# A change to a kernel

A Trainium2 kernel in raw Bass. Each change is traced through the code before it is run; then its result is given, and at the end why.

## The inputs

The reference program's inputs, by name, type and shape:

~~~text
x: float32 [4, 512, 256]
ctx_1024: float32 [4, 512, 256]
g_xattn: float32 [1]
g_ffn: float32 [1]
L0_xattn_Wq: float32 [256, 256]
L0_xattn_bq: float32 [256]
L0_xattn_Wk: float32 [256, 256]
L0_xattn_bk: float32 [256]
L0_xattn_Wv: float32 [256, 256]
L0_xattn_bv: float32 [256]
L0_xattn_Wo: float32 [256, 256]
L0_xattn_bo: float32 [256]
L0_ffn_w_router: float32 [256, 8]
L0_ffn_fc1_w: float32 [8, 256, 512]
L0_ffn_fc2_w: float32 [8, 256, 256]
L0_ffn_gate_w: float32 [256, 512]
L0_ffn_up_w: float32 [256, 512]
L0_ffn_down_w: float32 [512, 256]
~~~

## The kernel

This version passes the check below. Parts that the changes do not touch are left out, as marked.

~~~python
from contextlib import ExitStack
import concourse.bass as bass
from concourse import mybir
P = 128
ALU = mybir.AluOpType
ACT = mybir.ActivationFunctionType
AX = mybir.AxisListType
F32 = mybir.dt.float32
F32R = mybir.dt.float32r
U32 = mybir.dt.uint32
I32 = mybir.dt.int32
def flamingo_layer(nc, x, ctxT, g_xattn, g_ffn, WqT, bq, WkT, bk, WvT, bv, WoT, bo,
                   w_router, fc1_w, fc2_w, gate_w, up_w, down_w, out):
    B, S, D = x.shape
    H = 16
    DK = D // H
    T = B * S
    NT = T // P
    TB = S // P
    DC = D // P
# ... lines 21 to 25 left out
    G = 4
    NG = H // G
# ... lines 28 to 38 left out
    UR = 32
# ... lines 40 to 59 left out
    token_y = nc.dram_tensor("token_y", (2 * T + SLOTS * P, D), F32, kind="Internal").ap()
    with ExitStack() as stack:
        def sb(name, shape, dt=F32):
            return stack.enter_context(nc.sbuf_tensor(name, shape, dt))
        def sem(name):
            return stack.enter_context(nc.semaphore(name))
        def sems(name, n):
            return [sem(f"{name}{i}") for i in range(n)]
        ident = sb("ident", [P, P])
        before = sb("before", [P, P])
        ones = sb("ones", [P, P])
        W = {n: sb(f"w_{n}", [P, DC, D]) for n in "qkvo"}
# ... lines 72 to 75 left out
        wdown = sb("wdown", [P, IC, D])
        fc2 = sb("fc2", [P, IE // P, E, D])
# ... lines 78 to 80 left out
        bv_wide = sb("bv_wide", [P, DC, P])
        bo_row = sb("bo_row", [P, D])
        tg_bo = sb("tg_bo", [P, D])
        gates = sb("gates", [P, 2])
        tg = sb("tg", [P, 2])
        X = sb("X", [P, NT, D])
# ... lines 87 to 96 left out
        R2 = sb("R2", [P, 8192])
        R3 = sb("R3", [P, 8192])
        R4 = sb("R4", [P, NT * VROW + 1024])
        PS = stack.enter_context(nc.psum_tensor("PS", [P, 8, 512], F32))
        fc1 = R3[:, :].rearrange("p (c e n) -> p c e n", c=DC, e=E)
        XN = R2[:, 0:2048].rearrange("p (s t d) -> p s t d", s=2, t=TB)
        XNT = R2[:, 2048:4096].rearrange("p (s c n) -> p s c n", s=2, c=DC)
        CT = R2[:, 4096:6144].rearrange("p (s c n) -> p s c n", s=2, c=DC)
        QP = R3[:, 4096:8192].rearrange("p (j a n) -> p j a n", j=4, a=2)
        QS = [QK[:, 1024 * g:1024 * (g + 1)].rearrange("p (h n) -> p h n", h=2) for g in range(NG)]
        KST = [QK[:, 4096 + 1024 * g:4096 + 1024 * (g + 1)].rearrange("p (h n) -> p h n", h=2) for g in range(NG)]
# ... lines 108 to 110 left out
        OT = [R4[:, NT * VROW + 512 * i:NT * VROW + 512 * (i + 1)] for i in range(2)]
        nmax = sb("nmax", [P, 2, G * TB])
        nmax_parts = sb("nmax_parts", [P, 2, 2, G * TB])
        mparts = sb("mparts", [2 * G * TB, 2, P])
# ... lines 115 to 117 left out
        SCALES = W["v"][:, :, :].rearrange("p c d -> p (c d)")
        CTX = CH[:, :, :].rearrange("p t d -> p (t d)")[:, 24:24 + TURNED // 2 * S].rearrange("p (n s) -> p n s", s=S)
        LAST = W["k"][:, :, :].rearrange("p c d -> p (c d)").rearrange("p (q w) -> p q w", q=TB)
# ... lines 121 to 123 left out
        HS = R1[:, 4096:8192].rearrange("p (s c n) -> p s c n", s=2, c=IC)
        XG = R4[:, 3072:3072 + UN * DT].rearrange("p (s d) -> p s d", s=UN)
        XGT = R4[:, 768:1536].rearrange("p (s d) -> p s d", s=UN)
        HE = R4[:, 1536:2304].rearrange("p (s d) -> p s d", s=UN)
        HET = R4[:, 2304:3072].rearrange("p (s d) -> p s d", s=UN)
# ... lines 129 to 174 left out
        w_in = {n: sem(f"w_in_{n}") for n in ("q", "k", "v", "o", "router", "shared", "fc1", "fc2", "bias", "small")}
        x_in = sems("x_in", B)
        ct_in = sems("ct_in", 2)
        const_ready, consts, units_io = sem("const_ready"), sem("consts"), sem("units_io")
        fu1_dve, fu1_act, fu2_dve, fu2_act = (sem(n) for n in ("fu1_dve", "fu1_act", "fu2_dve", "fu2_act"))
        scaled = sem("scaled")
        ln_stats, ln_mv, ln_ve, ln_rstd = sem("ln_stats"), sem("ln_mv"), sem("ln_ve"), sem("ln_rstd")
# ... lines 182 to 188 stand in the diff
        va_ones = sem("va_ones")
        ld_group = sems("ld_group", NG)
        kones = sem("kones")
        smax_done, max_ready = sems("smax_done", 2), sem("max_ready")
        high_max, split_ready, mt_done, m_ready = sem("high_max"), sem("split_ready"), sem("mt_done"), sem("m_ready")
        m_in = sems("m_in", 2)
        summed = sem("summed")
        st_done, exp_done, pv_done, sums_out = sems("st_done", 2), sem("exp_done"), sem("pv_done"), sem("sums_out")
        ot_t, rden_ready, ctx_ready = sem("ot_t"), sem("rden_ready"), sem("ctx_ready")
        ctx_in, den_in, scale_out = sems("ctx_in", 2), sems("den_in", 2), sems("scale_out", 2)
        scale_ready, scale_in, ctx_scaled = sem("scale_ready"), sems("scale_in", 2), sem("ctx_scaled")
        ct_t, wo_done, x1_ready = (sem(n) for n in ("ct_t", "wo_done", "x1_ready"))
        ctt_ready, h2t_ready = sems("ctt_ready", DC), sems("h2t_ready", DC)
        wr_zero, lt_done, lt_ready = sem("wr_zero"), sem("lt_done"), sem("lt_ready")
        tg_bo_ready, x_biased = sem("tg_bo_ready"), sem("x_biased")
        h2_ready, h2_t, lg_done, lg_ready = (sem(n) for n in ("h2_ready", "h2_t", "lg_done", "lg_ready"))
        dve_route, chosen, ranked, placed = sem("dve_route"), sem("chosen"), sem("ranked"), sem("placed")
        counted, table_ready, gap_ready, exp_sc = sem("counted"), sem("table_ready"), sem("gap_ready"), sem("exp_sc")
        tokens_in, token_of, dest_ready, combined = (sem(n) for n in ("tokens_in", "token_of", "dest_ready", "combined"))
        zero_ready, zero_out, padded, scattered = sem("zero_ready"), sem("zero_out"), sem("padded"), sem("scattered")
        gu_done, silu_ready, hs_ready, down_done, base_ready = (sem(n) for n in ("gu_done", "silu_ready", "hs_ready", "down_done", "base_ready"))
        xg_in = sems("xg_in", UN)
        xg_t, xgt_ready, h1_done, se_ready, he_ready, he1 = (sem(n) for n in ("xg_t", "xgt_ready", "h1_done", "se_ready", "he_ready", "he1"))
        he_t, het_ready, y_done, y_ready = (sem(n) for n in ("he_t", "het_ready", "y_done", "y_ready"))
        y_out = sems("y_out", UN)
        ga_in = sems("ga_in", B)
        tile_ready, out_done = sem("tile_ready"), sem("out_done")
# ... lines 216 to 221 left out
        def rows_in(j):
            return sum(16 * UP if mixed(i) else 16 for i in range(j % UN, j + 1, UN))
        def table_column(j):
            return WHOLE + MIXED_AT.index(j) if mixed(j) else WHOLE_AT.index(j)
        def units(m):
# ... lines 227 to 234 stand in the diff
            qt, r = m // 2, m % 2
            return i, (h, r, qt), 2 * TB * r + TB * h + qt
        def maxima(tiles):
# ... lines 238 to 244 stand in the diff
            if n:
                TURNS.append(("sums", n - 1))
# ... lines 247 to 253 stand in the diff
        BE = B - 2
        COMBINED = ((0, 0, 0, 8), (2, 2, 2, 2))
        TAIL = TB * GROUPS - 6
        WARM = 16
        USERS = [("wo", 0, 0), ("wo", 0, 1), ("wo", 1, 0), ("wo", 1, 1), ("h2_t", 0, 0), ("h2_t", 0, 1), ("wo", 2, 0),
# ... lines 259 to 262 left out
        def bank(kind, b, part=0):
            return 4 + USERS.index((kind, b, part)) % 3
# ... lines 265 to 270 left out
        def down_bank(b, t):
            return 6 + t // 2 if b < B - 1 else 4 + t
# ... lines 273 to 288 stand in the diff
        def times(i):
            return 16 * (i // 2 + 1)
        @block.sync
        def _(sp):
            sp.dma_start(CT[:, 0, :, :], ctxT[:, 0:S].rearrange("(c p) n -> p c n", p=P)).then_inc(ct_in[0], 16)
            sp.dma_start(W["k"][:, :, :], WkT.rearrange("(c p) n -> p c n", p=P)).then_inc(w_in["k"], 16)
            sp.dma_start(W["q"][:, :, :], WqT.rearrange("(c p) n -> p c n", p=P)).then_inc(w_in["q"], 16)
            sp.dma_start(CT[:, 1, :, :], ctxT[:, S:2 * S].rearrange("(c p) n -> p c n", p=P)).then_inc(ct_in[1], 16)
# ... lines 297 to 300 left out
            sp.dma_start(bv_col[:, :], bv.rearrange("(c p) -> p c", p=P), allow_slow_non_contiguous=True)\
              .then_inc(w_in["small"], 16)
            for t_, src in ((gates[:, 0:1], g_xattn), (gates[:, 1:2], g_ffn), (bo_row[:, :], bo)):
                sp.dma_start(t_, src.partition_broadcast(P)).then_inc(w_in["small"], 16)
            sp.dma_start(W["o"][:, :, :], WoT.rearrange("(c p) n -> p c n", p=P)).then_inc(w_in["o"], 16)
            def store_parts(b):
                for j in range(4):
                    dst = k_scr if j < 2 else q_scr
                    sp.wait_ge(low_ready, 4 * b + j + 1)
                    sp.dma_start(dst[b, :, (j % 2) * P:(j % 2 + 1) * P, :].rearrange("a p n -> p a n"), QP[:, j, :, :])\
# ... lines 311 to 314 left out
            def load_group(i, pieces=range(UNIT)):
                b, g = divmod(i, NG)
                if i >= NG:
                    for r in range(2):
                        sp.wait_ge(st_done[r], G // 2 * TB * (i - NG + 1))
                else:
                    sp.wait_ge(kones, g + 1)
                rows = slice(g * G * DK, (g + 1) * G * DK)
                for piece in pieces:
                    t, r = divmod(piece, 2)
                    at = slice(HALF * r + t * DK, HALF * r + (t + 1) * DK)
                    sp.dma_start(QS[g][at, :, :].bitcast(F32),
                                 q_scr[b, Q_PART[t], rows, :].rearrange("(h r d) n -> r d h n", r=2, d=DK)[r])\
                      .then_inc(ld_group[g], 16)
                    sp.dma_start(KST[g][at, :, :].bitcast(F32),
                                 k_scr[b, K_PART[t], rows, :].rearrange("(h r d) n -> r d h n", r=2, d=DK)[r])\
                      .then_inc(ld_group[g], 16)
            def load_max(i):
                sp.wait_ge(m_ready, i + 1)
                for part in range(2):
                    sp.dma_start(QS[i % NG][KS + part:P:HALF, :, :].bitcast(F32).rearrange("p h n -> p (h n)"),
                                 mparts[G * TB * part:G * TB * (part + 1), i % 2, :]).then_inc(m_in[i % 2], 16)
            def load_sums(i):
                sp.wait_ge(summed, (TB - 1) * (i + 1))
                sp.dma_start(DENS[:, i % 2, :], OT[i % 2][DK:P:P // G, :].rearrange("j (q n) -> j q n", n=G * TB)).then_inc(den_in[i % 2], 16)
# ... lines 340 to 342 left out
            def load_scale(i):
                sp.wait_ge(scale_out[i % 2], times(i))
                if i == 0:
                    sp.wait_ge(v_done, 2 * B)
                wait(sp, ctx_scaled, i // 2)
                sp.dma_start(SCALES[64 * (i % 2):64 * (i % 2 + 1), :],
                             r_scr[i].unsqueeze(1).to_broadcast([G, DK, S])).then_inc(scale_in[i % 2], 16)
            def load_expert(e):
                e = slice(e, e + 1)
                for c in range(DC):
                    sp.dma_start(fc1[:, c, e, :], fc1_w[e, c * P:(c + 1) * P, :].rearrange("e p n -> p e n"))\
                      .then_inc(w_in["fc1"], 16)
                for c in range(IE // P):
                    sp.dma_start(fc2[:, c, e, :], fc2_w[e, c * P:(c + 1) * P, :].rearrange("e p n -> p e n"))\
                      .then_inc(w_in["fc2"], 16)
            EXPERTS_AT = {GROUPS - NG: (0,), GROUPS - 2: (1, 2)}
# ... lines 359 to 368 left out
            for i in range(GROUPS):
                if i and (i + 3) % NG == 0 and i + 3 < GROUPS:
                    parts_stored((i + 3) // NG)
# ... lines 372 to 383 left out
                if i == GROUPS - NG + 1:
                    for t_, src in ((wgate, gate_w), (wup, up_w), (wdown, down_w)):
                        sp.dma_start(t_[:, :, :], src.rearrange("(c p) n -> p c n", p=P)).then_inc(w_in["shared"], 16)
                    sp.wait_ge(wr_zero, 1)
                    sp.dma_start(wr[:, :, 0:E], w_router.rearrange("(c p) n -> p c n", p=P)).then_inc(w_in["router"], 16)
# ... lines 389 to 404 left out
            def rows_at(register, count, last):
                return bass.ds(sp.snap(register, min_val=0, max_val=last - count), count)
# ... lines 407 to 455 left out
        def _(pool):
# ... lines 457 to 460 left out
            nc.gpsimd.memset(ZERO[:, 0:D], 0.0).then_inc(zero_ready, 1)
            nc.gpsimd.memset(ZERO[:, D:D + 1], 16.0 * T).then_inc(zero_ready, 1)
            nc.gpsimd.memset(ZERO[:, D + 1:DT], -1.0).then_inc(zero_ready, 1)
# ... lines 464 to 489 left out
            for g in range(NG):
# ... lines 491 to 494 left out
            def split_max(i):
                pool.wait_ge(max_ready, maxima(G * TB * (i + 1)))
                if i >= 2:
                    pool.wait_ge(mt_done, i - 1)
                nc.gpsimd.tensor_copy(nmax_parts[:, i % 2, 0, :].bitcast(F32R), nmax[:, i % 2, :]).then_inc(high_max, 1)
                pool.wait_ge(high_max, i + 1)
                nc.gpsimd.tensor_tensor(nmax_parts[:, i % 2, 1, :], nmax[:, i % 2, :], nmax_parts[:, i % 2, 0, :],
                                        ALU.subtract).then_inc(split_ready, 1)
            pool.wait_ge(kones, NG)
            pool.wait_ge(w_in["small"], 64)
# ... lines 505 to 514 stand in the diff
                nc.gpsimd.tensor_tensor(rstd[:, sl], var_eps[:, sl], minus_half[:, sl], ALU.pow).then_inc(ln_rstd, 1)
                pool.wait_ge(wo_done, 2 * (b + 1))
                nc.gpsimd.iota(CH[:, sl, D], [[2 * P, TB]], base=2 * P * TB * b, channel_multiplier=2,
# ... lines 518 to 537 left out
            pool.wait_ge(units_io, 2 + UP)
            nc.gpsimd.iota(unit_io[:, 0, :], [[1, UP * MIXED]], base=0, channel_multiplier=0,
                           allow_small_or_imprecise_dtypes=True).then_inc(units_io, 1)
# ... lines 541 to 546 stand in the diff
                for t in tiles:
                    nc.gpsimd.tensor_tensor(X[:, t, :], X[:, t, :], tg_bo[:, :], ALU.add).then_inc(x_biased, 1)
            bias_x(range(4))
            split_max(1)
            def pack_out(i):
                pool.wait_ge(summed, (TB - 1) * (i + 1))
                for j in range(G):
                    at = G * DK * (i % 2) + DK * j
                    pool.dma_start(CTX[at:at + DK, i // 2, :], OT[i % 2][P // G * j:P // G * j + DK, :]).then_inc(ctx_in[i % 2], 16)
# ... lines 556 to 559 left out
            for i in range(TURNED):
# ... lines 561 to 564 left out
                split_max(i + 2)
# ... lines 566 to 592 left out
        @block.scalar
        def _(act):
            act.dma_start(W["v"][:, :, :], WvT.rearrange("(c p) n -> p c n", p=P)).then_inc(w_in["v"], 16)
# ... lines 596 to 609 stand in the diff
            act.wait_ge(scaled, 2)
            act.wait_ge(w_in["q"], 16)
            for c in range(DC):
                nc.scalar.activation(W["q"][:, c, :], W["q"][:, c, :], ACT.Copy, scale=0.25).then_inc(wq_scaled, 1)
            def xnt_copy(b):
                if b >= 2:
                    act.wait_ge(qk_done, 4 * (b - 1))
                for c in range(DC):
                    act.wait_ge(xt_done, 2 * b + c + 1)
                    nc.scalar.copy(XNT[:, b % 2, c, :], PS[:, c, :]).then_inc(xnt_ready, 1)
            def bias_of(j):
                return bias_sc[:, 1 - j // 2, j % 2:j % 2 + 1]
            def first_part(b, j):
                act.wait_ge(qk_done, 4 * b + j + 1)
                if b:
# ... lines 625 to 649 stand in the diff
                if b == B - 1:
                    max_rows(0)
                first_part(b, 3)
# ... lines 653 to 661 stand in the diff
                if kt == 0 and 2 <= i < TURNED + 2:
                    act.wait_ge(ctx_in[i % 2], G * times(i - 2))
                    act.wait_ge(den_in[i % 2], times(i - 2))
                if kt and i:
                    act.wait_ge(summed, (TB - 1) * (i - 1) + kt)
                nc.scalar.copy(PART[kt - 1] if kt else OT[i % 2], PS[:, ring_bank("sums", n), :]).then_inc(sums_out, 1)
            def h2t_first(b):
                act.wait_ge(h2_t, 2 * b + 1)
                nc.scalar.copy(H2T[:, 0, b * S:(b + 1) * S], PS[:, bank("h2_t", b, 0), :]).then_inc(h2t_ready[0], 1)
            for i in range(GROUPS):
                for kt in range(TB):
                    for j in range(G):
# ... lines 674 to 679 stand in the diff
                            h2t_first(n // 2 - 1)
                        if j == 2 and kt == 2 and i + 1 < GROUPS:
                            max_rows(i + 1)
# ... lines 683 to 704 left out
            nc.scalar.copy(XGT[:, 0, :], PS[:, 0, 0:D]).then_inc(xgt_ready, 1)
            def hidden_copy(j, u):
                act.wait_ge(he_t, j + 1)
                nc.scalar.copy(HET[:, u, :], PS[:, 4, 0:IE]).then_inc(het_ready, 1)
# ... lines 709 to 711 left out
            def unit_first(m, c):
# ... lines 713 to 717 left out
                for r, g in zip(fu_act, (2, 3)):
                    nc.scalar.copy(FU1[:, g, c:c + 1, :], fc1[:, c, unit_expert(r), :]).then_inc(fu1_act, 1)
            def unit_second(m):
                act.wait_ge(y_done, MIXED_AT[m] - UN + 1)
                for r, g in zip(fu_act, (2, 3)):
                    for c in range(IE // P):
                        nc.scalar.copy(FU2[:, g, c:c + 1, :], fc2[:, c, unit_expert(r), :]).then_inc(fu2_act, 1)
            for j in range(SLOTS):
# ... lines 726 to 729 left out
                if j + 1 < SLOTS:
                    act.wait_ge(xg_t, j + 2)
                    nc.scalar.copy(XGT[:, (u + 1) % UN, :], PS[:, 0, 0:D]).then_inc(xgt_ready, 1)
# ... lines 733 to 745 left out
        def _(dve):
# ... lines 747 to 755 left out
            def normalise(b, n0, dst, ready):
                dve.wait_ge(ln_rstd, n0 + b + 1)
                for t in range(TB):
                    tt = b * TB + t
                    nc.vector.tensor_scalar(dst(t), X[:, tt, :], mv[:, tt, 0:1], rstd[:, tt:tt + 1],
                                            ALU.subtract, ALU.mult).then_inc(ready, 1)
            def one_max(n):
                i, _, at = max_tile(n)
                dve.wait_ge(smax_done[n % 2], n // 2 + 1)
                nc.vector.tensor_reduce(nmax[:, i % 2, at:at + 1], PS[:, smax_bank(n), :], AX.X,
                                        ALU.max, negate=True).then_inc(max_ready, 1)
            early = iter(range(EARLY))
            def early_max(count):
                for _ in range(count):
                    one_max(next(early))
            def two_max(n):
# ... lines 772 to 774 left out
                nc.vector.tensor_reduce(nmax[:, i % 2, at:G * TB:G * TB // 2], PS[:, smax_bank(n):smax_bank(n) + 2, :], AX.X,
                                        ALU.max, negate=True).then_inc(max_ready, 1)
            def rest(b, j):
                dve.wait_ge(high_ready, 4 * b + j + 1)
                nc.vector.scalar_tensor_tensor(out=QP[:, j, 1, :], in0=PS[:, qk_bank(b, j), :],
                                               scalar=bias_sc[:, 1 - j // 2, j % 2:j % 2 + 1], in1=QP[:, j, 0, :],
                                               op0=ALU.add, op1=ALU.subtract).then_inc(low_ready, 1)
# ... lines 782 to 791 left out
            dve.wait_ge(scaled, 2)
            rest(0, 0)
            normalise_x(1)
            rest(0, 1)
            statistics_x(2)
            rest(0, 2)
            rest(0, 3)
            normalise_x(2)
            rest(1, 0)
            statistics_x(3)
            rest(1, 1)
            rest(1, 2)
# ... lines 804 to 815 stand in the diff
                    dve.wait_ge(scale_out[i % 2], times(i - 2))
                nc.vector.reciprocal(SCALE[:, i % 2, :], DENS[:, i % 2, :]).then_inc(scale_ready, 1)
            def denominators(i):
# ... lines 819 to 822 left out
                nc.vector.reciprocal(rden[:, i % 2, :, :], o[:, :, :, DK]).then_inc(rden_ready, 1)
            def head_out(i):
                dve.wait_ge(rden_ready, i - TURNED + 1)
                o = PS[:, 7, :].rearrange("p (q h w) -> p q h w", q=TB, h=G)
                nc.vector.tensor_tensor(
                    LAST[:, :, (i - TURNED) * G * DK:(i - TURNED + 1) * G * DK].rearrange("p q (h w) -> p q h w", h=G),
                    o[:, :, :, 0:DK], rden[:, i % 2, :, :].unsqueeze(3).to_broadcast([P, TB, G, DK]),
                    ALU.mult).then_inc(ctx_ready, 1)
            def bias_row():
                dve.wait_ge(bo_scaled, 1)
                dve.wait_ge(bvo_done, 1)
                nc.vector.scalar_tensor_tensor(out=tg_bo[:, :], in0=PS[:, 3, 0:D], scalar=tg[:, 0:1], in1=tg_bo[:, :],
                                               op0=ALU.mult, op1=ALU.add).then_inc(tg_bo_ready, 1)
# ... lines 836 to 838 left out
            def residual(b, halves=(0, 1)):
                dve.wait_ge(x_biased, TB * (b + 1))
                for h in halves:
                    dve.wait_ge(wo_done, 2 * b + h + 1)
                    tt = slice(b * TB + 2 * h, b * TB + 2 * h + 2)
                    nc.vector.scalar_tensor_tensor(out=X[:, tt, :], in0=PS[:, bank("wo", b, h), :].rearrange("p (t d) -> p t d", t=2),
                                                   scalar=tg[:, 0:1], in1=X[:, tt, :], op0=ALU.mult, op1=ALU.add)\
# ... lines 846 to 871 left out
            def shared_out(b, h):
                dve.wait_ge(down_done, 2 * b + h + 1)
                tt = slice(b * TB + 2 * h, b * TB + 2 * h + 2)
                nc.vector.scalar_tensor_tensor(out=X[:, tt, :], in0=PS[:, 6 + h, :].rearrange("p (t d) -> p t d", t=2),
                                               scalar=tg[:, 1:2], in1=X[:, tt, :], op0=ALU.mult, op1=ALU.add)\
                    .then_inc(base_ready, 1)
            def shared_tile(t):
                dve.wait_ge(down_done, 2 * (B - 1) + t + 1)
                nc.vector.scalar_tensor_tensor(out=X[:, NT - TB + t, :], in0=PS[:, down_bank(B - 1, t), 0:D],
                                               scalar=tg[:, 1:2], in1=X[:, NT - TB + t, :], op0=ALU.mult, op1=ALU.add)\
# ... lines 882 to 892 left out
            def choose(b):
# ... lines 894 to 899 left out
                step(nc.vector.tensor_copy(CH[:, sl, D + 1], ixf[:, sl, 0]))
# ... lines 901 to 944 left out
            def tabulate_units():
# ... lines 946 to 950 left out
                many([nc.vector.tensor_reduce(un[:, 1, :], rest_gt[:, :, :], AX.X, ALU.add),
                      nc.vector.tensor_copy(taken[:, 0:1], capped[:, 0:1]),
                      nc.vector.tensor_tensor(taken[:, 1:E], capped[:, 1:E], capped[:, 0:E - 1], ALU.subtract)])
# ... lines 954 to 957 left out
                many([nc.vector.tensor_scalar(hop[:, 1, :], un[0:1, 0, :], -float(UR), float(CAP), ALU.mult, ALU.add),
                      nc.vector.tensor_tensor(hop[:, 2, :], taken[0:1, 1:E + 1], taken[0:1, 0:E], ALU.subtract)])
# ... lines 960 to 973 left out
            def tail(n):
# ... lines 975 to 991 left out
                if n == 5:
                    place(0)
# ... lines 994 to 1001 stand in the diff
                    for h in range(2):
                        if t is not None:
# ... lines 1004 to 1036 left out
            nc.vector.tensor_tensor(sc[:, 0, :], mx8[:, :, 1], mx8[:, :, 0], ALU.subtract).then_inc(gap_ready, 1)
# ... lines 1038 to 1045 left out
            def scales():
# ... lines 1047 to 1050 left out
                step(nc.vector.tensor_scalar(scg[:, 0, :], sc[:, 3, :], tg[:, 1:2], None, ALU.mult))
                step(nc.vector.tensor_scalar(scg[:, 1, :], sc[:, 0, :], tg[:, 1:2], None, ALU.mult))
            def slot_result(j):
# ... lines 1054 to 1056 left out
                nc.vector.tensor_copy(YE[:, u, :], PS[:, 5 + u, 0:D]).then_inc(y_ready, 1)
            def destination(j):
                u = j % UN
                dve.wait_ge(xg_in[u], rows_in(j))
                nc.vector.scalar_tensor_tensor(out=destf[:, j:j + 1], in0=XG[:, u, D + 1:DT], scalar=eidf[:, table_column(j):table_column(j) + 1],
                                               in1=XG[:, u, D:D + 1], op0=ALU.not_equal, op1=ALU.add).then_inc(token_of, 1)
# ... lines 1063 to 1126 left out
        def _(pe):
            mm = nc.tensor.matmul
            pe.wait_ge(consts, 1)
            for _ in range(WARM):
                mm(PS[:, 7, 0:P], ones[:, :], ones[:, :], start=True, stop=True)
            pe.wait_ge(consts, 3)
            def rows_transpose(b):
                for c in range(DC):
                    pe.wait_ge(xn_ready, TB * (b + 1))
                    if b:
                        pe.wait_ge(xnt_ready, 2 * b)
                    pe.wait_ge(va_ready, 2 * b if b == B - 1 else 1)
                    for t in range(TB):
                        last = nc.tensor.transpose(PS[:, c, t * P:(t + 1) * P], XN[:, b % 2, t, c * P:(c + 1) * P], ident[:, :])
                    last.then_inc(xt_done, 1)
            def scores_for_max(n):
                i, (h, r, qt), _ = max_tile(n)
                b, g = divmod(i, NG)
                if n % (G * TB) == 0:
                    pe.wait_ge(ld_group[g], 16 * 2 * UNIT * (b + 1))
                at = slice(HALF * r, HALF * r + KS)
                if n == 0:
# ... lines 1149 to 1162 stand in the diff
            def turn_free(*name):
                if TURN_OF[name] < 4:
                    return
                kind, n, *j = TURNS[TURN_OF[name] - 4]
                if kind == "score":
# ... lines 1168 to 1180 stand in the diff
                for _ in range(count):
                    scores_for_max(next(early))
# ... lines 1183 to 1210 stand in the diff
                    pe.wait_ge(wq_scaled, DC)
                w, src = (W["k"], CT) if j < 2 else (W["q"], XNT)
                for c in range(DC):
                    last = mm(PS[:, qk_bank(b, j), :], w[:, c, (j % 2) * P:(j % 2 + 1) * P], src[:, b % 2, c, :],
                              start=(c == 0), stop=(c == DC - 1))
                last.then_inc(qk_done, 1)
# ... lines 1217 to 1222 stand in the diff
            chunk(0, 1)
            value_rows(1, 0, (0,))
            rows_transpose(0)
            value_rows(1, 0, (1,))
            chunk(0, 2)
            chunk(0, 3)
# ... lines 1229 to 1235 stand in the diff
                chunk(b, 1)
# ... lines 1237 to 1249 stand in the diff
                              start=True, stop=True, tile_position=(0, 32 * j))
                last.then_inc(pv_done, 1)
            def out_transpose(i):
                pe.wait_ge(summed, (TB - 1) * (i + 1))
                pe.wait_ge(max_ready, maxima(G * TB * GROUPS))
                wait(pe, ctx_ready, i - TURNED)
                for qt in range(TB):
                    last = nc.tensor.transpose(PS[:, 7, qt * P:(qt + 1) * P], OT[i % 2][:, qt * P:(qt + 1) * P], ident[:, :])
                last.then_inc(ot_t, 1)
            def bank_free(kind, b, part=0):
                n = USERS.index((kind, b, part))
                if n < 3:
                    pe.wait_ge(max_ready, maxima(G * TB * GROUPS))
                    return
                kind, b, part = USERS[n - 3]
                if kind == "ctx_t":
                    pe.wait_ge(ctt_ready[part], 1)
                if kind == "wo":
                    pe.wait_ge(x1_ready, 2 * b + part + 1)
                if kind == "h2_t":
                    pe.wait_ge(h2t_ready[part], b + 1)
                if kind == "router":
                    pe.wait_ge(lg_ready, b + 1)
                if kind == "rank":
                    pe.wait_ge(placed, b + 1)
            def last_transpose():
                pe.wait_ge(ctx_ready, GROUPS - TURNED)
                bank_free("ctx_t", B - 1, 1)
                for t in range(TB):
                    last = nc.tensor.transpose(PS[:, bank("ctx_t", B - 1, 1), t * P:(t + 1) * P], LAST[:, t, :], ident[:, :])
                last.then_inc(ct_t, 1)
            def out_projection(b, halves=(0, 1)):
                pe.wait_ge(w_in["o"], 16)
# ... lines 1283 to 1285 left out
                for h in halves:
                    bank_free("wo", b, h)
                    for t in range(2):
                        for c in range(DC):
                            last = mm(PS[:, bank("wo", b, h), t * D:(t + 1) * D],
                                      ctt(b, c)[:, (2 * h + t) * P:(2 * h + t + 1) * P],
                                      W["o"][:, c, :], start=(c == 0), stop=(c == DC - 1))
                    last.then_inc(wo_done, 1)
            def h2_transpose(b):
                pe.wait_ge(h2_ready, TB * (b + 1))
                for c in range(DC):
                    bank_free("h2_t", b, c)
                    for t in range(TB):
                        last = nc.tensor.transpose(PS[:, bank("h2_t", b, c), t * P:(t + 1) * P],
                                                   CH[:, b * TB + t, c * P:(c + 1) * P], ident[:, :])
                    last.then_inc(h2_t, 1)
            def router(b):
                pe.wait_ge(w_in["router"], 16)
# ... lines 1304 to 1306 left out
                for t in range(TB):
                    for c in range(DC):
                        last = mm(PS[32 * t:32 * (t + 1), bank("router", b), 0:P], wr[:, c, :],
                                  H2T[:, c, b * S + t * P:b * S + (t + 1) * P],
                                  start=(c == 0), stop=(c == DC - 1), tile_position=(0, 32 * t))
                last.then_inc(lt_done, 1)
# ... lines 1313 to 1315 left out
            def rank(b):
                sl = slice(b * TB, (b + 1) * TB)
                at = PS[:, bank("rank", b), 0:TB * E]
                pe.wait_ge(chosen, b + 1)
# ... lines 1320 to 1332 stand in the diff
                if n == 1:
                    out_projection(1, (0,))
# ... lines 1335 to 1342 left out
                    out_projection(2, (1,))
                    h2_transpose(1)
# ... lines 1345 to 1352 stand in the diff
                pe.wait_ge(m_in[i % 2], 32 * (i // 2 + 1))
                if i < NG:
# ... lines 1355 to 1364 stand in the diff
                    mm(PS[:, ring_bank("score", TB * i + kt, j), :], KST[g][at, h, kt * P:(kt + 1) * P], QS[g][at, h, :],
                       start=True, stop=True).then_inc(st_done[r], 1)
                for kt in range(TB):
                    s = smax_schedule(i, kt)
                    mx = [lambda n=TB * s + qt: scores_for_max(n) for qt in range(TB)] if s is not None else \
                        [lambda: None] * TB
                    scores(kt, 0)
# ... lines 1372 to 1377 stand in the diff
                    mx[2]()
                    mx[3]()
# ... lines 1380 to 1388 left out
            def gate_or_up(b, c, k):
                n = IC * b + c
                if k == 0:
                    if n == 0:
                        pe.wait_ge(w_in["shared"], 48)
# ... lines 1394 to 1403 left out
                for d in range(DC):
                    last = mm(PS[:, gu_bank(n, k), :], w[:, d, c * P:(c + 1) * P], H2T[:, d, b * S:(b + 1) * S],
                              start=(d == 0), stop=(d == DC - 1))
                if k == 1:
                    last.then_inc(gu_done, 1)
# ... lines 1409 to 1411 left out
            def down_part(b, c, t):
# ... lines 1413 to 1415 left out
                last = mm(PS[:, down_bank(b, t), half * D:(half + 1) * D], HS[:, b % 2, c, t * P:(t + 1) * P],
                          wdown[:, c, :], start=(c == 0 and half == 0), stop=(c == IC - 1), skip_group_check=True)
                if c == IC - 1 and (t % 2 or b == B - 1):
                    last.then_inc(down_done, 1)
# ... lines 1420 to 1427 left out
            def count():
                pe.wait_ge(placed, B)
                bank_free("count", 0)
                mm(PS[:, bank("count", 0), 0:E], ones[:, :], PRE[:, NT, :], start=True, stop=True).then_inc(counted, 1)
# ... lines 1432 to 1461 left out
            pe.wait_ge(w_in["fc1"], 16 * DC * E)
            pe.wait_ge(w_in["fc2"], 16 * (IE // P) * E)
# ... lines 1464 to 1472 left out
            def transpose_rows(j):
# ... lines 1474 to 1476 left out
                for c in range(DC):
                    last = nc.tensor.transpose(PS[:, 0, c * P:(c + 1) * P], XG[:, u, c * P:(c + 1) * P], ident[:, :])
                last.then_inc(xg_t, 1)
            def transpose_hidden(j):
# ... lines 1481 to 1483 left out
                for c in range(IE // P):
                    last = nc.tensor.transpose(PS[:, 4, c * P:(c + 1) * P], HE[:, u, c * P:(c + 1) * P], ident[:, :])
                last.then_inc(he_t, 1)
            def first_product(j):
# ... lines 1488 to 1490 left out
                if mixed(j):
# ... lines 1492 to 1494 left out
                    for c in range(DC):
                        for g in range(UP):
                            last = mm(PS[UR * g:UR * (g + 1), 1 + u, :], XGT[:, u, c * P + UR * g:c * P + UR * (g + 1)],
                                      FU1[:, g, c, :], start=(c == 0), stop=(c == DC - 1), tile_position=(0, UR * g))
                else:
                    e = expert_of(expert1[u])
                    for c in range(DC):
                        last = mm(PS[:, 1 + u, :], XGT[:, u, c * P:(c + 1) * P], fc1[:, c, e, :],
                                  start=(c == 0), stop=(c == DC - 1))
                last.then_inc(h1_done, 1)
            def second_product(j):
# ... lines 1506 to 1508 left out
                if mixed(j):
# ... lines 1510 to 1512 left out
                    for c in range(IE // P):
                        for g in range(UP):
                            last = mm(PS[UR * g:UR * (g + 1), 5 + u, 0:D], HET[:, u, c * P + UR * g:c * P + UR * (g + 1)],
                                      FU2[:, g, c, :], start=(c == 0), stop=(c == IE // P - 1), tile_position=(0, UR * g))
                else:
                    e = expert_of(expert2[u])
                    for c in range(IE // P):
                        last = mm(PS[:, 5 + u, 0:D], HET[:, u, c * P:(c + 1) * P], fc2[:, c, e, :],
                                  start=(c == 0), stop=(c == IE // P - 1))
                last.then_inc(y_done, 1)
# ... lines 1523 to 1560 left out
def kernel(**inputs):
# ... lines 1562 to 1565 left out
    B, S, D = a['x'].shape
# ... lines 1567 to 1577 left out
    for name, v in zip(_INS, laid):
        v = _np.ascontiguousarray(v)
        arrays[f"in_{name}_dram"] = v
        args.append(nc.dram_tensor(f"in_{name}_dram", v.shape, mybir.dt.from_np(v.dtype), kind="ExternalInput").ap())
    args.append(nc.dram_tensor("out_dram", (B, S, D), F32, kind="ExternalOutput").ap())
# ... lines 1583 to 1585 left out
~~~

## The check

Each version is built for the chip and then run in the instruction-level simulator with its race detector on. The run must end, and the outputs must be finite and agree with the reference within bounds. A version can fail by a data race, a semaphore race, a deadlock, NaN or inf, wrong values, a read of memory that it has not written, or a refusal by the build. The simulator fills memory that was never written with NaN and refuses most reads of bytes that still belong to an earlier tile. The race detector takes semaphore waits and drains, with what follows from them, as order. Queue order serves between TensorE's matmuls and transposes, except in the row-tile case below; on another engine it does not order a compute instruction's write after an earlier compute instruction's read, whatever the distance. It also counts as data races, when nothing orders them, two engines on one PSUM bank and 32-partition quadrant, reads included; two matmuls from different row tiles of one tiling mode into one bank and quadrant; and two Pool instructions in which different Q7 cores both read or both write the same 16 partitions, the cores being counted from each operand's start partition. A wait on an engine's compute instruction covers its earlier compute instructions. Most reads of SBUF or PSUM bytes last written under another tensor's name are refused, padding included.

## Change 1, to the kernel above

~~~diff
--- before.py
+++ after.py
@@ -182,7 +182,7 @@
         xn_ready, xt_done, xnt_ready = sem("xn_ready"), sem("xt_done"), sem("xnt_ready")
         qk_done, v_done = sem("qk_done"), sem("v_done")
         wq_scaled = sem("wq_scaled")
-        high_ready, low_ready = sem("high_ready"), sem("low_ready")
+        high_ready, low_ready, full_ready = sem("high_ready"), sem("low_ready"), sem("full_ready")
         qp_out = sems("qp_out", 4)
         va_ready = sem("va_ready")
         bv_ready, bvo_done, bo_scaled = sem("bv_ready"), sem("bvo_done"), sem("bo_scaled")
@@ -227,8 +227,7 @@
             return range(UP * m, UP * (m + 1))
         STEPS = GROUPS * TB
         EARLY = 7 * G
-        EARLY_V = ((0, 0, 0, 0), (0, 0, 0, 0), (0, 0, 0, 0), (1, 1, 2, 2))
-        EARLY_J = ((0, 0, 0, 0), (0, 0, 0, 0), (2, 2, 2, 2), (2, 2, 4, 4))
+        EARLY_J = ((0, 0, 0, 0), (0, 0, 0, 0), (2, 2, 2, 2), (4, 4, 4, 4))
         def max_tile(n):
             i, m = divmod(n, G * TB)
             h, m = divmod(m, 2 * TB)
@@ -238,7 +237,10 @@
             return min(tiles, EARLY) + max(tiles - EARLY, 0) // 2
         TURNS = []
         for n in range(STEPS):
-            TURNS += [("score", n, 0), ("score", n, 1), ("score", n, 2)]
+            TURNS += [("score", n, 0), ("score", n, 1)]
+            if n < 2:
+                TURNS.append(("v", n))
+            TURNS.append(("score", n, 2))
             if n % TB == 2 and n // TB + 1 < GROUPS:
                 TURNS.append(("max", n // TB + 1))
             TURNS.append(("score", n, 3))
@@ -247,7 +249,7 @@
         TURNS.append(("sums", STEPS - 1))
         TURN_OF = {name: turn for turn, name in enumerate(TURNS)}
         def ring_bank(*name):
-            return TURN_OF[name] % 4
+            return (TURN_OF[name] + 2) % 4
         def smax_schedule(i, kt):
             s = 4 * i + EARLY // TB + kt
             return s if s < GROUPS * G else None
@@ -273,16 +275,14 @@
         def qk_bank(b, j):
             return 2 + j if b < B - 1 or j < 2 else j - 2
         def smax_bank(n):
-            if n < 7:
+            if n < 2 * TB:
                 return (7, 6)[n % 2]
-            if n < 14:
-                return (7, 1)[n % 2]
-            return (6, 4, 5)[n % 3] if n < EARLY else 4 + (n - EARLY) % 4
+            return (7, 6, 4, 5)[n % 4] if n < EARLY else 4 + (n - EARLY + 2) % 4
         def max_user(n):
             users = [m for m in range(n) if smax_bank(m) == smax_bank(n)]
             return maxima(users[-1] + 1 if users[-1] < EARLY else users[-1] + 2 - users[-1] % 2) if users else 0
         def v_bank(b, h):
-            return ((0, 6), (6, 7), (6, 0), (6, 0))[b][h]
+            return ((0, 6), (6, 7), (6, 0))[b][h]
         def ctt(b, c):
             n = DC * b + c
             return CTX[:, n, :] if n < TURNED // 2 else CTT
@@ -505,10 +505,13 @@
             for c in range(DC):
                 nc.gpsimd.tensor_scalar(bv_wide[:, c, :], ones[:, :], bv_col[:, c:c + 1], None, ALU.mult).then_inc(bv_ready, 1)
             pool.wait_ge(bv_ready, DC)
-            split_max(0)
             pool.wait_ge(scaled, 3)
             nc.gpsimd.tensor_scalar(tg_bo[:, :], bo_row[:, :], tg[:, 0:1], None, ALU.mult).then_inc(bo_scaled, 1)
             pool.wait_ge(bo_scaled, 1)
+            def rest_of_parts(b, j):
+                pool.wait_ge(full_ready, 4 * (b - 2) + j + 1)
+                pool.wait_ge(low_ready, 4 * b + j)
+                nc.gpsimd.tensor_tensor(QP[:, j, 1, :], QP[:, j, 1, :], QP[:, j, 0, :], ALU.subtract).then_inc(low_ready, 1)
             def rstd_second(b):
                 pool.wait_ge(ln_ve, B + b + 1)
                 sl = slice(b * TB, (b + 1) * TB)
@@ -541,6 +544,11 @@
             nc.gpsimd.iota(unit_io[:, 1, :], [[UR, UP * MIXED]], base=0, channel_multiplier=0,
                            allow_small_or_imprecise_dtypes=True).then_inc(units_io, 1)
             pool.wait_ge(units_io, 4 + UP)
+            for b in (2, 3):
+                for j in range(4):
+                    if b == 3 and j == 2:
+                        split_max(0)
+                    rest_of_parts(b, j)
             pool.wait_ge(xn_ready, NT)
             pool.wait_ge(tg_bo_ready, 1)
             def bias_x(tiles):
@@ -596,14 +604,14 @@
             act.dma_start(X[:, 0:TB, :], x[0].rearrange("(t p) d -> p t d", p=P)).then_inc(x_in[0], 16)
             for t_, src in ((bias_qk[:, 0, :], bq), (bias_qk[:, 1, :], bk)):
                 act.dma_start(t_, src).then_inc(w_in["bias"], 16)
-            def v_copy(b, h):
+            def v_copy(b, at_bank, h):
                 act.wait_ge(v_done, 2 * b + h + 1)
                 at = slice(b * TB + 2 * h, b * TB + 2 * h + 2)
                 nc.scalar.copy(VA[:, at, 0:H * VS].rearrange("p t (h w) -> p t h w", w=VS)[:, :, :, 0:DK],
-                               PS[:, v_bank(b, h), :].rearrange("p (t h w) -> p t h w", t=2, w=DK)).then_inc(va_ready, 1)
+                               at_bank.rearrange("p (t h w) -> p t h w", t=2, w=DK)).then_inc(va_ready, 1)
             act.wait_ge(va_ones, 1)
-            v_copy(0, 0)
-            v_copy(0, 1)
+            v_copy(0, PS[:, v_bank(0, 0), :], 0)
+            v_copy(0, PS[:, v_bank(0, 1), :], 1)
             act.wait_ge(w_in["bias"], 32)
             nc.scalar.activation(bias_sc[:, 0, :], bias_qk[:, 0, :], ACT.Copy, scale=0.25).then_inc(scaled, 1)
             nc.scalar.activation(bias_sc[:, 1, :], bias_qk[:, 1, :], ACT.Copy).then_inc(scaled, 1)
@@ -625,25 +633,30 @@
                     act.wait_ge(qp_out[j], 16 * b)
                 nc.scalar.activation(QP[:, j, 0, :].bitcast(F32R), PS[:, qk_bank(b, j), :], ACT.Identity, bias=bias_of(j),
                                      scale=1.0).then_inc(high_ready, 1)
+                if b >= 2:
+                    nc.scalar.activation(QP[:, j, 1, :], PS[:, qk_bank(b, j), :], ACT.Identity, bias=bias_of(j),
+                                         scale=1.0).then_inc(full_ready, 1)
             def max_rows(i):
                 act.wait_ge(mt_done, i + 1)
                 if i >= 2:
                     act.wait_ge(m_in[i % 2], 32 * (i // 2))
-                nc.scalar.copy(mparts[:, i % 2, :], PS[0:2 * G * TB, ring_bank("max", i) if i else 7, 0:P]).then_inc(m_ready, 1)
+                nc.scalar.copy(mparts[:, i % 2, :], PS[0:2 * G * TB, ring_bank("max", i) if i else 2, 0:P]).then_inc(m_ready, 1)
             def load_context(b):
                 act.wait_ge(v_done, 2 * (b - 1))
                 act.dma_start(CT[:, b % 2, :, :], ctxT[:, b * S:(b + 1) * S].rearrange("(c p) n -> p c n", p=P)).then_inc(ct_in[b % 2], 16)
             for b in range(B):
-                if b > 1:
+                if b == 2:
                     for h in range(2):
-                        v_copy(b, h)
+                        v_copy(b, PS[:, v_bank(b, h), :], h)
+                    act.wait_ge(w_in["small"], 64)
+                    nc.scalar.activation(tg[:, :], gates[:, :], ACT.Tanh).then_inc(scaled, 1)
                 first_part(b, 0)
                 first_part(b, 1)
                 if b + 2 < B:
                     load_context(b + 2)
                 if b == 0:
                     xnt_copy(0)
-                    v_copy(1, 0)
+                    v_copy(1, PS[:, v_bank(1, 0), :], 0)
                 if 0 < b < B - 1:
                     xnt_copy(b + 1)
                 first_part(b, 2)
@@ -653,9 +666,7 @@
                 if b == 0:
                     xnt_copy(1)
                 if b == 0:
-                    v_copy(1, 1)
-            act.wait_ge(w_in["small"], 64)
-            nc.scalar.activation(tg[:, :], gates[:, :], ACT.Tanh).then_inc(scaled, 1)
+                    v_copy(1, PS[:, v_bank(1, 1), :], 1)
             def sums_copy(n):
                 i, kt = divmod(n, TB)
                 act.wait_ge(pv_done, n + 1)
@@ -674,6 +685,10 @@
                         act.wait_ge(st_done[j % 2], G // 2 * (TB * i + kt) + j // 2 + 1)
                         if i:
                             act.wait_ge(pv_done, TB * (i - 1) + kt + 1)
+                        if i == 0 and kt == 2 and j == 2:
+                            act.wait_ge(v_done, 2 * B)
+                        if i == 0 and kt < 2 and j == 2:
+                            v_copy(B - 1, PS[:, ring_bank("v", kt), :], kt)
                         nc.scalar.activation(PT[:, kt, j, :], PS[:, ring_bank("score", TB * i + kt, j), :], ACT.Exp).then_inc(exp_done, 1)
                         n = TB * i + kt - TAIL
                         if j == 3 and n in (2, 4):
@@ -804,12 +819,8 @@
             rest(1, 3)
             normalise_x(3)
             for b in (2, 3):
-                for t in range(TB):
-                    early_max(EARLY_V[b][t])
                 for j in range(4):
                     early_max(EARLY_J[b][j])
-                    rest(b, j)
-            early_max(EARLY - sum(map(sum, EARLY_V + EARLY_J)))
             def scale_of(i):
                 dve.wait_ge(den_in[i % 2], times(i))
                 if i >= 2:
@@ -994,8 +1005,9 @@
                     statistics(2)
             def normalised(b):
                 normalise(b, B, lambda t: CH[:, b * TB + t, 0:D], h2_ready)
+            bias_row()
+            early_max(EARLY - sum(map(sum, EARLY_J)))
             dve.wait_ge(consts, 9)
-            bias_row()
             for i in range(GROUPS):
                 for kt in range(TB):
                     t = smax_schedule(i, kt)
@@ -1149,14 +1161,8 @@
                     pe.wait_ge(va_ready, 4)
                 if n == 1:
                     pe.wait_ge(va_ready, 5)
-                if n == 7:
-                    pe.wait_ge(xnt_ready, 2 * B)
-                if n == 14:
-                    pe.wait_ge(low_ready, 4 * (B - 1))
-                if n == 15:
-                    pe.wait_ge(va_ready, 7)
-                if n == EARLY + 3:
-                    pe.wait_ge(m_ready, 1)
+                if n == 10:
+                    pe.wait_ge(full_ready, 4)
                 wait(pe, max_ready, max_user(n))
                 mm(PS[:, smax_bank(n), :], QS[g][at, h, qt * P:(qt + 1) * P], KST[g][at, h, :],
                    start=True, stop=True).then_inc(smax_done[n % 2], 1)
@@ -1168,13 +1174,17 @@
                     pe.wait_ge(exp_done, G * n + j[0] + 1)
                 if kind == "max":
                     pe.wait_ge(m_ready, n + 1)
+                if kind == "v":
+                    pe.wait_ge(va_ready, 2 * (B - 1) + n + 1)
                 if kind == "sums":
                     pe.wait_ge(sums_out, n + 1)
             def max_transpose(i):
                 pe.wait_ge(split_ready, i + 1)
+                if i == 0:
+                    pe.wait_ge(full_ready, 5)
                 if i:
                     turn_free("max", i)
-                nc.tensor.transpose(PS[0:2 * G * TB, ring_bank("max", i) if i else 7, 0:P],
+                nc.tensor.transpose(PS[0:2 * G * TB, ring_bank("max", i) if i else 2, 0:P],
                                     nmax_parts[:, i % 2, :, :].rearrange("p a n -> p (a n)"), ident[:, :]).then_inc(mt_done, 1)
             early = iter(range(EARLY))
             def early_scores(count):
@@ -1183,28 +1193,23 @@
             def value_rows(b, h, tiles=(0, 1)):
                 pe.wait_ge(w_in["v"], 16)
                 pe.wait_ge(ct_in[b % 2], 16 * (b // 2 + 1))
-                if (b, h) in ((1, 0), (2, 0), (3, 0)):
-                    pe.wait_ge(va_ready, (2, 3, 5)[b - 1])
-                if b >= 2 and h == 1:
+                if (b, h) in ((1, 0), (2, 0)):
+                    pe.wait_ge(va_ready, (2, 3)[b - 1])
+                if b == 2 and h == 1:
                     pe.wait_ge(xnt_ready, 2 * b + 1)
-                if b == B - 1 and h == 0:
-                    pe.wait_ge(max_ready, 6)
                 for t in (2 * h + n for n in tiles):
                     for c in range(DC):
                         last = mm(PS[:, v_bank(b, h), (t % 2) * D:(t % 2 + 1) * D], CT[:, b % 2, c, t * P:(t + 1) * P],
                                   W["v"][:, c, :], start=(c == 0), stop=(c == DC - 1))
                     if t % 2:
                         last.then_inc(v_done, 1)
-                    early_scores(EARLY_V[b][t])
             def chunk(b, j):
                 if j == 2:
                     pe.wait_ge(xnt_ready, 2 * (b + 1))
-                if b:
+                if b == 1 or b == 2:
                     pe.wait_ge(low_ready, 4 * (b - 1) + j + 1)
-                if b == B - 1 and j == 2:
-                    pe.wait_ge(va_ready, 2 * B)
-                if b == B - 1 and j == 3:
-                    pe.wait_ge(max_ready, 14)
+                if b == B - 1:
+                    pe.wait_ge(full_ready, j + 1)
                 if j < 2:
                     pe.wait_ge(w_in["k"], 16)
                 else:
@@ -1217,6 +1222,13 @@
                 if b == B - 1 and j == 2:
                     max_transpose(0)
                 early_scores(EARLY_J[b][j])
+            def bias_product():
+                pe.wait_ge(bv_ready, DC)
+                pe.wait_ge(w_in["o"], 16)
+                pe.wait_ge(full_ready, 6)
+                for c in range(DC):
+                    last = mm(PS[:, 3, 0:D], bv_wide[:, c, :], W["o"][:, c, :], start=(c == 0), stop=(c == DC - 1))
+                last.then_inc(bvo_done, 1)
             value_rows(0, 0)
             value_rows(0, 1)
             chunk(0, 0)
@@ -1229,7 +1241,7 @@
             rows_transpose(1)
             value_rows(1, 1)
             for b in range(1, B):
-                if b > 1:
+                if b == 2:
                     value_rows(b, 0)
                     value_rows(b, 1)
                 chunk(b, 0)
@@ -1237,13 +1249,26 @@
                 if b + 1 < B:
                     rows_transpose(b + 1)
                 chunk(b, 2)
+                if b == B - 1:
+                    bias_product()
                 chunk(b, 3)
+            def last_value_rows(h):
+                turn_free("v", h)
+                if h == 0:
+                    pe.wait_ge(full_ready, 7)
+                for t in (2 * h, 2 * h + 1):
+                    for c in range(DC):
+                        last = mm(PS[:, ring_bank("v", h), (t % 2) * D:(t % 2 + 1) * D], CT[:, (B - 1) % 2, c, t * P:(t + 1) * P],
+                                  W["v"][:, c, :], start=(c == 0), stop=(c == DC - 1))
+                last.then_inc(v_done, 1)
             def values(i, kt):
                 b, g = divmod(i, NG)
                 n = TB * i + kt
                 pe.wait_ge(exp_done, G * (n + 1))
                 turn_free("sums", n)
                 if n == 0:
+                    pe.wait_ge(va_ready, 2 * (B - 1))
+                if n == TB * NG * (B - 1):
                     pe.wait_ge(va_ready, 2 * B)
                 for j in range(G):
                     last = mm(PS[32 * j:32 * j + VW, ring_bank("sums", n), :], VA[:, b * TB + kt, (g * G + j) * VS:(g * G + j) * VS + VW], PT[:, kt, j, :],
@@ -1320,13 +1345,6 @@
                 bank_free("rank", b)
                 mm(at, before[:, :], OHS[:, sl, :].rearrange("p t e -> p (t e)"), start=True, stop=False)
                 mm(at, ones[:, :], PRE[:, sl, :].rearrange("p t e -> p (t e)"), start=False, stop=True).then_inc(ranked, 1)
-            def bias_product():
-                pe.wait_ge(bv_ready, DC)
-                pe.wait_ge(w_in["o"], 16)
-                pe.wait_ge(low_ready, 4 * B - 2)
-                for c in range(DC):
-                    last = mm(PS[:, 3, 0:D], bv_wide[:, c, :], W["o"][:, c, :], start=(c == 0), stop=(c == DC - 1))
-                last.then_inc(bvo_done, 1)
             def tail(n):
                 if n == 0:
                     out_projection(0)
@@ -1345,8 +1363,7 @@
                 if n == 5:
                     rank(0)
                     router(1)
-            bias_product()
-            early_scores(2)
+            early_scores(EARLY - sum(map(sum, EARLY_J)))
             pe.wait_ge(consts, 9)
             for i in range(GROUPS):
                 b, g = divmod(i, NG)
@@ -1355,10 +1372,10 @@
                     pe.wait_ge(kones, g + 1)
                 def scores(kt, j):
                     n = G * (TB * i + kt) + j
-                    if n < 2:
-                        pe.wait_ge(low_ready, 4 * B - 1 + n)
-                    if n == 3:
+                    if n == 1:
                         pe.wait_ge(tg_bo_ready, 1)
+                    if n == 2:
+                        pe.wait_ge(full_ready, 8)
                     turn_free("score", TB * i + kt, j)
                     h, r = divmod(j, 2)
                     at = slice(HALF * r, HALF * r + KM)
@@ -1372,6 +1389,8 @@
                     scores(kt, 1)
                     mx[0]()
                     mx[1]()
+                    if i == 0 and kt < 2:
+                        last_value_rows(kt)
                     scores(kt, 2)
                     if kt == 2 and i + 1 < GROUPS:
                         max_transpose(i + 1)
~~~

### Trace

1. Hunks in order.
- A semaphore `full_ready` is added.
- `EARLY_V` goes, and `EARLY_J` row 3 becomes (4, 4, 4, 4).
- `TURNS` gains ("v", 0) and ("v", 1), and `ring_bank` shifts by 2.
- `smax_bank` changes and `v_bank` loses batch 3.
- Pool gets `rest_of_parts` for batches 2 and 3, with `split_max(0)` moved among them.
- ACT: `v_copy` takes its bank, a second Identity writes `QP[:, j, 1, :]` for b >= 2, max row 0 moves to bank 2, the tanh moves to b == 2, and batch 3's V copies move into the group loop.
- DVE drops `rest(b, j)` for b >= 2, and `bias_row` moves.
- PE: new waits in `scores_for_max`, `turn_free`, `max_transpose`, `value_rows` and `chunk`. `bias_product` moves, `value_rows` is called only for b == 2 inside the batch loop, `last_value_rows` is new, and the waits of `values` and `scores` change.

2. Sizes: B=4, TB=4, G=4, NG=4, GROUPS=16, DC=2, EARLY=28. The `EARLY_J` sum is 8+16=24. PE then issues 4 more, and DVE reads 24 and then 4. The counts agree.

3. Early score banks. n=0..7 use 7,6 alternately. n=8..27 use 7,6,4,5. n=28 gives 4+(2%4)=6, n=29 gives 7, n=30 gives 4, n=31 gives 5. `two_max` reads two adjacent banks, 6,7 or 4,5, so the pairs hold. Is bank 4 free at n=10? It last held qk(2,2), and bank 5 held qk(2,3). `pe.wait_ge(full_ready, 4)` covers ACT's reads of both, and DVE no longer reads them. n=28 waits for `maxima(26)`=26, where tile 25 was the last user of bank 6. Closed.

4. Residual parts. ACT writes QP 0, then QP 1, with `full_ready` on the second. Pool waits for `full_ready` 4(b-2)+j+1 and `low_ready` 4b+j. The first trip (2,0) waits for 1 and 8, and the last (3,3) for 8 and 15. Two engines increment `low_ready`, but Pool's first increment follows DVE's eighth, so no wait is ambiguous. ACT rewrites QP at b=3 after `qp_out[j]` >= 48, and that store waited for Pool's `low_ready`. Pool reads and writes SBUF only. Closed.

5. Can `split_max(0)` lock up? It waits for `max_ready` 16. Tiles 0..15 are issued by the end of `chunk(3, 1)`, before `max_transpose(0)` in `chunk(3, 2)`. Pool has finished (3,0) and (3,1) by then, needing `full_ready` 6. Pool's earlier wait for `scaled` 3 is met by the tanh at b == 2, ahead of `first_part(2, 0)`. Tile 16 needs `ld_group[1]`. The old version needed it earlier, at `chunk(3, 1)`, so the SP order that served there still serves. No cycle appears.

6. Ring turns. score(0,0) has bank 2, score(0,1) bank 3, v0 bank 0, score(0,2) bank 1, score(0,3) bank 2, score(1,0) bank 3, score(1,1) bank 0, v1 bank 1. The first four have no `turn_free` wait.
- Bank 2 held max transpose 0. `load_max(0)` waits for `m_ready` 1, and PE waits for `m_in[0]` 32.
- Bank 3 held the bias product. `tg_bo_ready` 1 is waited for at n == 1.
- Bank 0 held qk(3,2). `full_ready` 7 is waited for.
- Bank 1 held qk(3,3). `full_ready` 8 is waited for at n == 2.
- score(1,1) follows v0 through `va_ready` 7, v1 follows score(0,2) through `exp_done` 3, and score(2,0) follows v1 through `va_ready` 8.

Closed. Before them, max transpose 0 waits for `full_ready` 5 against qk(3,0) in bank 2, and `bias_product` for `full_ready` 6 against qk(3,1) in bank 3.

7. V rows of batch 3. `v_copy` waits for `v_done` 7 and 8, and `last_value_rows` supplies them at kt 0 and 1. `values` waits for `va_ready` 8 at n=48, the first step of batch 3. `load_scale(0)` still waits for `v_done` 8 before it overwrites `W["v"]`. The layout line of PT is left out. ACT's `v_done` wait at kt == 2, j == 2 stands ahead of that exp.

8. Which waits go with the removed `value_rows(3, 0)`? It held `pe.wait_ge(ct_in[b % 2], 16 * (b // 2 + 1))`, which for b=3 is `ct_in[1]` >= 32. Now `if b == 2:` guards the call. Does something else wait before CT slot 1 is read? In `chunk(3, 0)`, the condition j == 2 is false. `if b == 1 or b == 2` is false. `if b == B - 1: pe.wait_ge(full_ready, 1)` applies, then `w_in["k"]` 16. The next lines are `w, src = (W["k"], CT) if j < 2` and a matmul on `src[:, b % 2, c, :]`, that is `CT[:, 1, c, :]`. The body of `chunk` is fully printed, as its line numbers are contiguous through both diff and listing, and it holds no `ct_in` wait.

9. Who writes those bytes? `load_context(3)`, on ACT at b == 1 after `first_part(1, 1)`, issues the DMA into `CT[:, 1, :, :]` and increments `ct_in[1]` from 16 to 32. PE's last wait on that semaphore was `value_rows(1, ...)`, for 16, which is satisfied by batch 1's load.

10. Does a chain order the completion anyway? `full_ready` 1 comes from ACT's `first_part(2, 0)`, queued after the DMA was issued. That shows only that ACT issued it. The Trainium skill's DMA page says data has landed only once the full completion increment is there, and the issuing sequencer does not hold later work for it. Batch 2's `value_rows` waits for `ct_in[0]` 32, a different semaphore and a different transfer, and the same page says nothing orders DMAs across engines. `xnt_ready`, `qp_out`, `ld_group` and `max_ready` stem from X, the stores or earlier loads, none from this context load. The printed lines give no other waiter on `ct_in`.

11. So `chunk(3, 0)` and `chunk(3, 1)` read CT slot 1 unordered with the DMA write, and `last_value_rows`, which has no `ct_in` wait either, does the same later. In time the transfer likely ends well before, so the values could come out right, but the race detector takes only waits and drains as order.

12. Other places, briefly. `rows_transpose(3)` waits for `va_ready` 6, covering v(2,1) in bank 0. `value_rows(2, 0)` waits for `va_ready` 3 for bank 6. Tile 1 waits for `va_ready` 5 before it takes bank 6 from v(2,0). These close.

13. Ranking. The lost wait on `ct_in[1]` >= 32 is missing on every schedule and is met at `chunk(3, 0)`, before the group loop. Nothing else found fails. The forecast is a data race on SBUF between the context load's DMA and the TensorE read.

Verdict before the run: it fails with a data race (chance of passing: 4 in 100).

### Result

The version failed with a data race.

~~~text
RaceCondition: Single-core race (core 0)
READ(R2) without proper synchronization with prior op WRITE(R2) that updates ct_in1 to 32, but this READ only waited on ct_in1 >= 16. The prior op is SDMA packets on HWDGE queue of Activation (qActDynamicHW) engines 0,1,2,3,4,5,6,7,8,9,10,11,12,13,14,15 (#5 on engine 0).
Prior Instruction I-1970 : ACT DMACopy wait:S[v_done]>=4 out=[dt.float32@R2_set+5120:[[8192, 128], [512, 2], [1, 512]]] in=[dt.float32@in_ctx_1024T_dram_set+1536:[[2048, 128], [262144, 2], [1, 512]]] queue=qActDynamicHW mode=Copy oob_is_err=True cce_op=AluOpType.bypass single_packet=False ant_dge_precooked=True  update:S[ct_in1]+=16
Current Instruction I-6411 :  PE Matmult wait:S[w_in_k]>=16 out=[dt.float32@PS_set+1024:[[4096, 128], [1, 512]]] in=[dt.float32@R2_set+5120:[[8192, 128], [1, 512]], dt.float32@w_k_set:[[512, 128], [1, 128]]] start_tensor_calc=True stop_tensor_calc=False tile_size=(128, 128) tile_position=(0, 0) 
~~~

## Trying a fix

Steps 8 to 11 found this fault. I-1970 is `load_context(3)`, which brings `ct_in1` to 32. I-6411 is the first matmul of `chunk(3, 0)` on `CT[:, 1, 0, :]` in R2, behind only the older wait for 16. `last_value_rows` reads the same slot later and needs the same order.

~~~diff
--- before.py
+++ after.py
@@ -1211,4 +1211,5 @@
                 if b == B - 1:
                     pe.wait_ge(full_ready, j + 1)
+                    pe.wait_ge(ct_in[b % 2], 16 * (b // 2 + 1))
                 if j < 2:
                     pe.wait_ge(w_in["k"], 16)
~~~

For b=3 the new wait is `ct_in[1]` >= 32, ahead of both K chunks and, by PE queue order, of `last_value_rows`. The load needs only `v_done` 4, which PE supplied in batch 1, so no cycle arises. The extra wait takes no bank or slot. The remaining risk is a fault the first one hid, in Pool's residual parts, the shifted ring, or PT overwriting CT, whose layout is left out. The printed orders close, so a pass is likely. Chance of passing: 83 in 100.

The patched version passed the check.

The run confirms that the added wait orders the load before `chunk(3, 0)` and, by queue order, before `last_value_rows`; the patched version was not run on a chip. It cures the fault and gives up no part of the change. For j = 1 to 3 the wait is already met. The forecast's "needs only `v_done` 4" is too narrow: ACT issues the load behind `first_part(1, 1)`, which waits for `qk_done` 6, also supplied in batch 1.

## Why change 1 failed

The deciding rule is on the Trainium skill's DMA page: data has landed only at the full completion count, and issuing the DMA proves nothing about its end.

Before the change, `value_rows(3, 0)` waited for `ct_in[1]` >= 32 on PE ahead of `chunk(3, 0)`, and the later reads of slot 1 relied on that wait. On a chip nothing orders the read after the load, so batch 1's context could be read.

The trace in hindsight. The forecast was right. Step 8 decided it, by asking which wait left with `value_rows(3, 0)`. Steps 9 and 10 hold as well: they named the write and rejected `full_ready` as proof of landing.

One item of step 1 is false: it lists new waits in `value_rows`, where the diff only narrows or removes waits. The forecast does not rest on it. Step 7 noted that the layout of PT is left out, and step 5 leans on left-out SP lines for `ld_group[1]`. The patched version differs from the failing one only by the one wait, so its pass settles both doubts, and the bank reuse of steps 3, 6 and 12, for the checker. The second unordered reader of step 11, `last_value_rows`, is covered there by PE's earlier wait.

To carry over. When a change moves or drops a step that reads a DMA-loaded buffer, list the semaphore waits inside it and check that every other reader of that buffer still follows a wait for the full completion count. A semaphore raised by the engine that issued the DMA does not by itself replace it; it does if that engine, before raising it, waited for the full count or for a signal that follows such a wait.
